# A change to a kernel

A Trainium2 kernel in raw Bass. Each change is traced through the code before it is run; then its result is given, and at the end why.

## The inputs

From the reference program:

~~~python
kernel_name = 'mk_seq_preln_d1_jaxref_r8_8eafc3'
~~~

The reference program's inputs, by name, type and shape:

~~~text
L0_attn_x: float32 [8, 512, 128]
L0_attn_in_proj_w: float32 [256, 128]
L0_attn_conv_w: float32 [128, 8]
L0_attn_conv_b: float32 [128]
L0_attn_x_proj_w: float32 [40, 128]
L0_attn_dt_proj_w: float32 [128, 8]
L0_attn_dt_proj_b: float32 [128]
L0_attn_A_log: float32 [128, 16]
L0_attn_D_param: float32 [128]
L0_attn_out_proj_w: float32 [128, 128]
L0_attn_ln1_g: float32 [128]
L0_attn_ln1_b: float32 [128]
L0_attn_ln2_g: float32 [128]
L0_attn_ln2_b: float32 [128]
L0_attn_w1: float32 [512, 128]
L0_attn_b1: float32 [512]
L0_attn_w2: float32 [128, 512]
L0_attn_b2: float32 [128]
L0_ffn_router_w: float32 [128, 8]
L0_ffn_w1: float32 [8, 128, 256]
L0_ffn_w2: float32 [8, 256, 128]
~~~

## The kernel

This version passes the check below. Parts that the changes do not touch are left out, as marked.

~~~python
import concourse.bass as bass
from concourse import mybir
from contextlib import ExitStack
FP32 = mybir.dt.float32
FP32R = mybir.dt.float32r
BF16 = mybir.dt.bfloat16
ALU = mybir.AluOpType
ACT = mybir.ActivationFunctionType
AX = mybir.AxisListType
NB, T, D = 8, 512, 128
P = 128
NT = T // P
NS = 16
KC = 8
HF = 4
NE, FE = 8, 2
EPS_LN, EPS_TOP = 1e-5, 1e-9
EPS_PAIR = EPS_LN * EPS_LN / (1.0 + EPS_LN)
PAIR_GAIN = (1.0 + EPS_LN) ** -0.5
BCP = 96
BCR = 64
V_CONVB, V_DTB, V_D, V_G1, V_B1, V_G2, V_B2, V_FB, V_ALOG = 0, 1, 2, 3, 4, 5, 6, 7, 11
NV = V_ALOG + NS
R_H, R_B = 4, 3
UNITS = [(b, 0, T) for b in range(NB - 1)] + [(NB - 1, 0, T // 2), (NB - 1, T // 2, T // 2)]
NU = len(UNITS)
FIRST_ROUND, ROUNDS = -2, NU + 3
def length(b):
    return UNITS[b][2]
def blocks(b):
    return UNITS[b][2] // P
def goes_on(b):
    return b < NU and UNITS[b][1] > 0
NORMS, FRONT, SCAN, MIDDLE, EXPERT, TAIL = range(6)
def stages(i):
    out = []
    for b in (i + 2, i + 1, i, i - 1, i - 2, i - 3):
        if not 0 <= b < NU:
            b = None
        out.append(b)
    return out
def rounds(body):
    for i in range(FIRST_ROUND, ROUNDS):
        body(i)
def mamba_moe(nc, x, vecs, in_wT, conv_rows, xbc_wT, xdt_w, dt_wT, out_wT, w1T, w2T, b2, router_w,
              moe_w1, moe_w2, identity, select, tie_limit, out):
    ctx = ExitStack()
    with ctx:
        def sb(name, shape, dt=FP32):
            return ctx.enter_context(nc.sbuf_tensor(name, shape, dt))
        def sem(name):
            return ctx.enter_context(nc.semaphore(name))
        vec = sb("vec", [P, NV])
        inw = sb("inw", [P, 2 * D])
        convw = [sb(f"convw{k}", [P, KC, D], FP32R) for k in range(2)]
        zw = [sb(f"zw{k}", [P, D], FP32R) for k in range(2)]
        xbcw = sb("xbcw", [P, BCP])
        xdtw = sb("xdtw", [8, D])
        dtw = sb("dtw", [8, D])
        deltaw = sb("deltaw", [P, D])
        outw = sb("outw", [P, D])
        f1w = sb("f1w", [P, HF * P])
        f2w = sb("f2w", [P, HF, D])
        b2all = sb("b2all", [P, D])
        rw = sb("rw", [P, NE])
        rwp = [sb(f"rwp{k}", [P, NE], FP32R) for k in range(2)]
        m1wp = [sb(f"m1wp{k}", [P, NE, FE * P], FP32R) for k in range(2)]
        m2w = sb("m2w", [P, NE, FE, D])
        ident = sb("ident", [P, P])
        sel = sb("sel", [BCP, 2 * NS], BF16)
# ... lines 71 to 73 left out
        negA = sb("negA", [P, NS])
        neghalf = sb("neghalf", [P, 2, NT])
        gain1 = sb("gain1", [P, 1])
        xs = sb("xs", [P, NB * T])
        xa = sb("xa", [P, 4 * T])
        xc = sb("xc", [P, 2 * T])
# ... lines 80 to 82 left out
        bc = sb("bc", [BCR, 2 * T], FP32R)
        cw = sb("cw", [P, NB * NT * NE])
        stat = [sb(f"stat{k}", [P, NT, 6]) for k in range(4)]
        mv = [sb(f"mv{k}", [P, NT, 2]) for k in range(4)]
        vare = [sb(f"vare{k}", [P, 3 if k == 0 else 2, NT]) for k in range(4)]
        rstd = [sb(f"rstd{k}", [P, 2 if k == 0 else 1, NT]) for k in range(4)]
        shift = [sb(f"shift{k}", [P, 2 if k == 0 else 1, NT]) for k in range(4)]
        xn1 = sb("xn1", [P, T])
        xnT = [sb(f"xnT{k}", [P, KC - 1 + T], FP32R) for k in range(2)]
        crow = sb("crow", [2 * NS, T])
        reld = sb("reld", [P, T])
# ... lines 94 to 104 left out
        x3T = [sb(f"x3T{k}", [P, T], FP32R) for k in range(2)]
        rmax = sb("rmax", [P, NT])
        rlog = sb("rlog", [P, NT, NE])
        rexp = sb("rexp", [P, NT, NE])
        rsum = sb("rsum", [P, NT])
        pdif = sb("pdif", [P, NT, NE, NE])
        rank = sb("rank", [P, NT, NE])
        topp = sb("topp", [P, NT, NE])
        tsum = sb("tsum", [P, NT])
        tsafe = sb("tsafe", [P, NT])
        tinv = sb("tinv", [P, NT])
        hm = sb("hm", [P, 2 * FE, T])
        ym = sb("ym", [P, 2, T])
        convb = ym[:, :, :].rearrange("p a (k e) -> p (a k) e", e=D)
        convf = hm[:, 0:KC * D // T, :].rearrange("p a (k e) -> p (a k) e", e=D)
        m1w = hid[:, :, :].rearrange("p k (e f) -> p (k e) f", f=FE * P)
        def bank(name):
            return ctx.enter_context(nc.psum_tensor(name, [P, T], FP32))
# ... lines 123 to 131 left out
        gain1_done = sem("gain1_done")
        vare_done = [sem(f"vare_done{k}") for k in range(4)]
        rstd_done = [sem(f"rstd_done{k}") for k in range(4)]
        shift_done = [sem(f"shift_done{k}") for k in range(4)]
        norm_done = [sem(f"norm_done{k}") for k in range(4)]
        t1_mm, xnfull_done, xnhi_done, xnlo_done, conv_mm, xc_done = (
            sem("t1_mm"), sem("xnfull_done"), sem("xnhi_done"), sem("xnlo_done"), sem("conv_mm"), sem("xc_done"))
        convf_done, zw_split = sem("convf_done"), sem("zw_split")
        halohi_done, halolo_done = sem("halohi_done"), sem("halolo_done")
# ... lines 141 to 162 left out
        crows = nc.dram_tensor("crows", (2, NS, T), FP32, kind="Internal").ap()
        def of(t, b):
            at = b % (t.shape[1] // T) * T
            return t[:, at:at + length(b)]
        def xu(b):
            at = UNITS[b][0] * T + UNITS[b][1]
            return xs[:, at:at + length(b)]
        def wide(t, b):
            return t[:, 0:length(b)]
        def weights(b):
            at = b % NB * NT * NE
            return cw[:, at:at + blocks(b) * NE]
        def tok(ap, j):
            return ap[:, j * D:(j + 1) * D]
        def B_bank(b, n):
            return pBC[(b * NS + n) % R_B]
        def state_at(st, m):
            return (st[SCAN], m) if m < NS else (st[FRONT], m - NS)
        def slot_in(st, busy, idle):
            return busy if st[SCAN] is not None else idle
        FRONT_LOADS = 9
        BACK_LOADS = 7
        block = ctx.enter_context(nc.Block())
        xv = x.rearrange("b (j p) d -> p b j d", p=P)
        ov = out.rearrange("b (j p) d -> p b j d", p=P)
        xs4 = xs[:, :].rearrange("p (b j d) -> p b j d", b=NB, j=NT)
        @block.sync
        def _(sp):
# ... lines 191 to 193 left out
            sp.dma_start(inw[:, :], in_wT).then_inc(w_loaded, 16)
            sp.dma_start(convb, conv_rows.unsqueeze(0).broadcast_to([P, KC, D])).then_inc(w_loaded, 16)
            sp.dma_start(xbcw[:, :], xbc_wT).then_inc(w_loaded, 16)
            sp.dma_start(xdtw[:, :], xdt_w).then_inc(w_loaded, 16)
            sp.dma_start(dtw[:, :], dt_wT).then_inc(w_loaded, 16)
            sp.dma_start(sel[:, :], select).then_inc(w_loaded, 16)
            sp.dma_start(tie[:, :], tie_limit).then_inc(w_loaded, 16)
            sp.dma_start(xs4[:, 1:NB], xv[:, 1:NB]).then_inc(xr_loaded, 16)
            sp.dma_start(outw[:, :], out_wT).then_inc(wb_loaded, 16)
            sp.dma_start(f1w[:, :], w1T).then_inc(wb_loaded, 16)
            sp.dma_start(f2w[:, :, :], w2T).then_inc(wb_loaded, 16)
            sp.dma_start(b2all[:, :], b2.broadcast_to([P, D])).then_inc(wb_loaded, 16)
            sp.dma_start(rw[:, :], router_w).then_inc(wb_loaded, 16)
            sp.dma_start(m1w, moe_w1).then_inc(wb_loaded, 16)
            sp.dma_start(m2w[:, :, :, :], moe_w2).then_inc(wb_loaded, 16)
            for i in range(-1, ROUNDS):
                b = i + 1
                if b < NU:
# ... lines 212 to 216 left out
                    for q in range(4):
# ... lines 218 to 221 left out
                        sp.dma_start(hC[:, 4 * q:4 * q + 4, 0:length(b)],
                                     crows[b % 2:b % 2 + 1, 4 * q:4 * q + 4, 0:length(b)].broadcast_to([P, 4, length(b)])).then_inc(C_loaded[q], 16)
                b = i - 3
                if 0 <= b < NU:
                    sp.wait_ge(acc_done, b * NE + NE)
                    batch, j = UNITS[b][0], UNITS[b][1] // P
                    sp.dma_start(ov[:, batch, j:j + blocks(b)], xs4[:, batch, j:j + blocks(b)]).then_inc(stored, 16)
            sp.wait_ge(stored, 16 * NU)
        HIDDEN_AT = [2, 4, 6, 8, 10, 12, 14, 16]
        SILU_AT = [3, 5, 7, 9, 11, 13, 15, 17]
        OUT_AT = [5, 7, 9, 11, 13, 15, 17, 19]
        ACT_WEIGHS = (0, 2, 4, 6)
        WEIGH_AT = [6, 8, 10, 12, 14, 16, 18, 20]
        CONV_AT = (14, 14, 14, 15, 15, 16, 16, 16)
        FFN_AT = (12, 12, 13, 13)
        BANK = dict(t1=0, conv=0, bc=0, delta=0, z=0, h3=0, t3=1, router=1, out=1, t2=1, h0=1, h1=1, h2=1, ffn=1)
        def z_bank(st):
            return slot_in(st, BANK["z"], 1 - BANK["z"])
        def experts_at(slots, n, st):
            for e, slot in enumerate(slots):
                if slot < NS and slot == n and st[EXPERT] is not None:
                    yield st[EXPERT], e
                if slot >= NS and slot - NS == n and st[TAIL] is not None:
                    yield st[TAIL], e
        @block.tensor
        def _(pe):
# ... lines 248 to 255 left out
            def bank_of(st, k):
                return z_bank(st) if turns[k][0] == "z" else turns[k][3]
            def wait_bank(i, k):
                for back in range(1, 2 * len(turns)):
                    j = k - back
                    r = i if j >= 0 else i - 1
                    if r < FIRST_ROUND:
                        return
                    _, _, stage, _, read, per, nth = turns[j % len(turns)]
                    b = stages(r)[stage]
                    if bank_of(stages(r), j % len(turns)) == bank_of(stages(i), k) and b is not None:
                        pe.wait_ge(read, b * per + nth)
                        return
            def transposes(b, dst, src, done):
                for j in range(blocks(b)):
                    last = nc.tensor.transpose(tok(dst, j), tok(src, j), ident[:, :])
                last.then_inc(done, 1)
            pe.wait_ge(w_loaded, 16 * FRONT_LOADS)
            nc.tensor.matmul(pG[0][:, 0:D], xdtw[:, :], dtw[:, :], start=True, stop=True).then_inc(deltaw_mm, 1)
            pe.wait_ge(deltaw_done, 1)
            def product(st, name, b, part):
                pg = pG[z_bank(st) if name == "z" else BANK[name]]
                if name == "router":
                    pe.wait_ge(x3T_done, b + 1)
                    if b == 0:
                        pe.wait_ge(rw_split, 2)
                    for j in range(blocks(b)):
                        for k, (a, w) in enumerate(((0, 0), (0, 1), (1, 0))):
                            last = nc.tensor.matmul(pg[:, j * NE:(j + 1) * NE], x3T[a][:, j * P:(j + 1) * P],
                                                    rwp[w][:, :], start=(k == 0), stop=(k == 2))
                    last.then_inc(router_mm, 1)
                elif name == "out":
                    pe.wait_ge(yg_done, b + 1)
                    for j in range(blocks(b)):
                        last = nc.tensor.matmul(tok(pg, j), ysum[:, j * P:(j + 1) * P], outw[:, :], start=True, stop=True)
                    last.then_inc(out_mm, 1)
                elif name == "t1":
                    pe.wait_ge(norm_done[1], b + 1)
                    transposes(b, pg, xn1, t1_mm)
                elif name == "t2":
                    pe.wait_ge(norm_done[2], b + 1)
                    transposes(b, pg, xn2, t2_mm)
                elif name == "t3":
                    pe.wait_ge(norm_done[3], b + 1)
                    transposes(b, pg, xn2, t3_mm)
                elif name == "conv":
                    if part == 0:
                        pe.wait_ge(xnhi_done, b + 1)
                        if b == 0:
                            pe.wait_ge(convw_done, 2)
                    for k, (w, a) in enumerate(((0, 0), (1, 0), (0, 1))):
                        if part == 0 and k == 2:
                            pe.wait_ge(xnlo_done, b + 1)
                        last = nc.tensor.matmul(wide(pg, b), convw[w][:, part, :], xnT[a][:, part:part + length(b)],
                                                start=(part == 0 and k == 0), stop=(part == KC - 1 and k == 2))
                    if part == KC - 1:
                        last.then_inc(conv_mm, 1)
                elif name == "z":
                    if b == 0:
                        pe.wait_ge(zw_split, 2)
                    for k, (w, a) in enumerate(((0, 0), (1, 0), (0, 1))):
                        last = nc.tensor.matmul(wide(pg, b), zw[w][:, :], xnT[a][:, KC - 1:KC - 1 + length(b)], start=(k == 0), stop=(k == 2))
                    last.then_inc(z_mm, 1)
                elif name == "bc":
                    nc.tensor.matmul(pg[0:BCR, 0:length(b)], xbcw[:, 0:BCR], of(xc, b), start=True, stop=True).then_inc(bc_mm, 1)
                elif name == "delta":
                    pe.wait_ge(xc_done, b + 1)
                    nc.tensor.matmul(wide(pg, b), deltaw[:, :], of(xc, b), start=True, stop=True).then_inc(delta_mm, 1)
                elif name == "ffn":
                    if part >= blocks(b):
                        return
                    if part == 0:
                        pe.wait_ge(hid_done, HF * b + HF)
                    for k in range(HF):
                        last = nc.tensor.matmul(tok(pg, part), hid[:, k, part * P:(part + 1) * P], f2w[:, k, :],
                                                start=(k == 0), stop=(k == HF - 1))
                    if part == blocks(b) - 1:
                        last.then_inc(ffn_mm, 1)
                else:
                    k = int(name[1])
                    if k == 0:
                        pe.wait_ge(x2T_done, b + 1)
                    nc.tensor.matmul(wide(pg, b), f1w[:, k * P:(k + 1) * P], wide(x2T, b), start=True, stop=True).then_inc(hid_mm, 1)
            def broadcast(row, bank, b, done):
                nc.tensor.matmul(wide(bank, b), selr[:, row:row + 1].broadcast_to([BCR, P]), of(bc, b), start=True, stop=True).then_inc(done, 1)
            def broadcast_B(b, n):
                if n == 0:
                    pe.wait_ge(bc_done, b + 1)
                    if b == 0:
                        pe.wait_ge(selr_done, 1)
                if b * NS + n >= R_B:
                    pe.wait_ge(scan_done, b * NS + n - R_B + 1)
                broadcast(n, B_bank(b, n), b, B_mm)
            def expert_hidden(b, e):
                if e == 0:
                    pe.wait_ge(x3T_done, b + 1)
                    if b == 0:
                        pe.wait_ge(m1w_split, 2)
                for f in range(FE):
                    if b * NE + e >= 1:
                        pe.wait_ge(silu_done, b * NE * FE + e * FE + f - 1)
                    for k, (w, a) in enumerate(((0, 0), (1, 0), (0, 1))):
                        last = nc.tensor.matmul(wide(pH[f], b), m1wp[w][:, e, f * P:(f + 1) * P], wide(x3T[a], b),
                                                start=(k == 0), stop=(k == 2))
                    last.then_inc(ehid_mm, 1)
            def expert_out(b, e):
                pe.wait_ge(silu_done, b * NE * FE + e * FE + 2)
                if b * NE + e >= 1:
                    pe.wait_ge(ym_done, b * NE + e)
                for j in range(blocks(b)):
                    for f in range(FE):
                        last = nc.tensor.matmul(tok(pO, j), hm[:, (e % 2) * FE + f, j * P:(j + 1) * P], m2w[:, e, f, :],
                                                start=(f == 0), stop=(f == FE - 1))
                last.then_inc(eout_mm, 1)
            def experts(st, n):
                for b, e in experts_at(HIDDEN_AT, n, st):
                    expert_hidden(b, e)
                for b, e in experts_at(OUT_AT, n, st):
                    expert_out(b, e)
            def body(i):
                st = stages(i)
                if i == 1:
                    pe.wait_ge(wb_loaded, 16 * BACK_LOADS)
                for n in range(NS):
                    b, m = state_at(st, n + 2)
# ... lines 381 to 384 left out
                    for k, (name, slots, stage, *_) in enumerate(turns):
                        for part, slot in enumerate(slots):
                            b = st[stage] if slot < NS else st[stage + 1]
                            if slot % NS == n and b is not None:
                                if part == 0:
                                    wait_bank(i, k)
                                product(st, name, b, part)
                    if not (st[SCAN] is None and n == 2):
                        experts(st, n)
            rounds(body)
        @block.scalar
        def _(act):
# ... lines 397 to 401 left out
            DECAYS_AFTER = {13: (16, 17, 18)}
            def decays_before(i):
                if i == NU - 2:
                    return {4: (12, 13), 5: (14, 15), 14: (19, 20, 21), 15: (22, 23)}
                if i == NU - 1:
                    return {4: (8, 9, 10), 5: (11, 12), 10: (13, 14, 15)}
                return {4: (12, 13), 5: (14, 15), 14: (19, 20, 21, 22, 23), 15: (24, 25, 26, 27)}
            def decay(b, n):
                if n == 0:
                    act.wait_ge(delta_done, b + 1)
                    if b == 0:
                        act.wait_ge(negA_done, 1)
                if b >= 1:
                    act.wait_ge(scan_done, (b - 1) * NS + n + 1)
                nc.scalar.activation(dA[:, n, 0:length(b)], of(delta, b), ACT.Exp,
                                     scale=negA[:, n:n + 1]).then_inc(dA_done, 1)
            def normalise(k, b, dst, src):
                h, q = (0, k) if k < 2 else (k, 0)
                act.wait_ge(shift_done[h], b + 1)
                for j in range(blocks(b)):
                    last = nc.scalar.activation(tok(dst, j), tok(src, j), ACT.Identity,
                                                scale=rstd[h][:, q, j:j + 1], bias=shift[h][:, q, j:j + 1])
                last.then_inc(norm_done[k], 1)
            def weigh(b, e):
                act.wait_ge(eout_mm, b * NE + e + 1)
                if e == 0:
                    act.wait_ge(cw_done, b + 1)
                if b * NE + e >= 2:
                    act.wait_ge(acc_done, b * NE + e - 1)
                w = weights(b)
                for j in range(blocks(b)):
                    last = nc.scalar.activation(tok(ym[:, e % 2, :], j), tok(pO, j), ACT.Copy,
                                                scale=w[:, j * NE + e:j * NE + e + 1])
                last.then_inc(ym_done, 1)
            def body(i):
                st = stages(i)
                norms, front, middle, expert = st[NORMS], st[FRONT], st[MIDDLE], st[EXPERT]
                for n in range(NS):
                    if norms is not None and n == slot_in(st, 7, 11):
                        if norms >= 1:
                            act.wait_ge(xnhi_done, norms)
                            act.wait_ge(xnlo_done, norms)
                        normalise(1, norms, xn1, xu(norms))
                    if norms is not None and n == slot_in(st, 9, 11):
# ... lines 446 to 448 left out
                    if norms is not None and n == 12:
# ... lines 450 to 456 left out
                        else:
                            act.wait_ge(z_mm, norms)
                            act.wait_ge(conv_mm, norms)
                        act.wait_ge(xnfull_done, norms + 1)
                        if goes_on(norms):
                            at = length(norms - 1)
                            nc.scalar.activation(xnT[0][:, 0:KC - 1], xnT[0][:, at:at + KC - 1].bitcast(FP32), ACT.Copy).then_inc(halohi_done, 1)
                            act.wait_ge(halohi_done, sum(goes_on(k) for k in range(norms + 1)))
                        nc.scalar.activation(xnT[0][:, KC - 1:KC - 1 + length(norms)], wide(xn1, norms), ACT.Copy).then_inc(xnhi_done, 1)
                    if expert is not None and n == 1:
                        act.wait_ge(t3_mm, expert + 1)
# ... lines 468 to 470 left out
                    if front is not None and n == 2:
                        act.wait_ge(conv_mm, front + 1)
                        if front >= 2:
                            act.wait_ge(ysum_done, 2 * front - 3)
# ... lines 475 to 510 left out
                    if expert is not None and n == 5:
                        act.wait_ge(rlog_done, expert + 1)
                        nc.scalar.activation(rexp[:, 0:blocks(expert), :], rlog[:, 0:blocks(expert), :], ACT.Exp).then_inc(rexp_done, 1)
                    if middle is not None and n == 5:
                        if middle >= 1:
# ... lines 516 to 546 left out
        def _(dve):
            for part in xnT:
                nc.vector.memset(part[:, 0:KC - 1].bitcast(FP32), 0.0)
            nc.vector.memset(neghalf[:, :, :], -0.5).then_inc(consts_set, 1)
            def split(parts, whole, done):
                nc.vector.tensor_copy(parts[0], whole).then_inc(done, 1)
                dve.wait_ge(done, 1)
                nc.vector.tensor_tensor(parts[1], whole, parts[0].bitcast(FP32), ALU.subtract).then_inc(done, 1)
            def statistics(k, b, src):
                for j in range(blocks(b)):
                    last = nc.vector.bn_stats(stat[k][:, j, :], tok(src, j))
                last.then_inc(stats_done[k], 1)
            def gather(k, b):
                dve.wait_ge(stats_done[k], b + 1)
                if b >= 1:
                    dve.wait_ge(shift_done[k], b)
                for j in range(blocks(b)):
                    last = nc.vector.bn_aggr(mv[k][:, j, :], stat[k][:, j, :])
                last.then_inc(mv_done[k], 1)
            def drive(b, n):
                if n == 0:
                    dve.wait_ge(u_done, b + 1)
                dve.wait_ge(B_mm, b * NS + n + 1)
                nc.vector.tensor_tensor(wide(B_bank(b, n), b), of(u, b), wide(B_bank(b, n), b), ALU.mult).then_inc(dBx_done, 1)
            SUM_AT = 15
            def sum_pairs(b, q):
                a = 4 * q
                dve.wait_ge(hC_done, b * NS + 4 * q + 4)
                if q == 2:
                    dve.wait_ge(quad_added[1], 16 * (b + 1))
                nc.vector.tensor_tensor(hC[:, a:a + 2, 0:length(b)], hC[:, a:a + 2, 0:length(b)], hC[:, a + 2:a + 4, 0:length(b)], ALU.add).then_inc(quad_done, 1)
            def sum_quad(b, q):
                a = 4 * q
                dve.wait_ge(quad_done, 2 * b + q - 1)
                nc.vector.tensor_tensor(hC[:, a, 0:length(b)], hC[:, a, 0:length(b)], hC[:, a + 1, 0:length(b)], ALU.add).then_inc(quarter_done, 1)
            def sum_total(b, q):
                dve.wait_ge(quarter_done, 2 * b + q - 1)
                if q == 2:
                    if b >= 1:
                        dve.wait_ge(out_mm, b)
                    nc.vector.scalar_tensor_tensor(out=wide(ysum, b), in0=of(xc, b), scalar=vec[:, V_D:V_D + 1],
                                                   in1=hC[:, 4 * q, 0:length(b)], op0=ALU.mult, op1=ALU.add).then_inc(ysum_done, 1)
                else:
                    dve.wait_ge(ysum_done, 2 * b + q - 2)
                    nc.vector.tensor_tensor(wide(ysum, b), wide(ysum, b), hC[:, 4 * q, 0:length(b)],
                                            ALU.add).then_inc(ysum_done, 1)
            def router_head(b):
                dve.wait_ge(router_mm, b + 1)
                nt = blocks(b)
                logits = pG[BANK["router"]][:, 0:nt * NE].rearrange("p (j e) -> p j e", j=nt)
                nc.vector.tensor_reduce(rmax[:, 0:nt], logits, AX.X, ALU.max).then_inc(rchain, 1)
                dve.wait_ge(rchain, R_CHAIN * b + 1)
                nc.vector.tensor_tensor(rlog[:, 0:nt, :], logits, rmax[:, 0:nt].unsqueeze(2).broadcast_to([P, nt, NE]),
                                        ALU.subtract).then_inc(rlog_done, 1)
            def router_tail(b):
                count = [1]
                nt = blocks(b)
                def link(op):
                    count[0] += 1
                    op.then_inc(rchain, 1)
                    dve.wait_ge(rchain, R_CHAIN * b + count[0])
                def over_experts(t):
                    return t[:, 0:nt].unsqueeze(2).broadcast_to([P, nt, NE])
                dve.wait_ge(rexp_done, b + 1)
                link(nc.vector.tensor_tensor(pdif[:, 0:nt, :, :], rexp[:, 0:nt, :].unsqueeze(2).broadcast_to([P, nt, NE, NE]),
                                             rexp[:, 0:nt, :].unsqueeze(3).broadcast_to([P, nt, NE, NE]), ALU.subtract))
                before = pdif[:, 0:nt, :, :].rearrange("p t e j -> p t (e j)")
                link(nc.vector.tensor_tensor(before, before,
                                             tie[:, :].unsqueeze(1).broadcast_to([P, nt, NE * NE]), ALU.is_ge))
                nc.vector.tensor_reduce(rsum[:, 0:nt], rexp[:, 0:nt, :], AX.X, ALU.add)
                link(nc.vector.tensor_reduce(rank[:, 0:nt, :], pdif[:, 0:nt, :, :],
                                             AX.X, ALU.add))
                link(nc.vector.scalar_tensor_tensor(out=topp[:, 0:nt, :], in0=rank[:, 0:nt, :], scalar=2.0, in1=rexp[:, 0:nt, :],
                                                    op0=ALU.is_lt, op1=ALU.mult))
                link(nc.vector.tensor_reduce(tsum[:, 0:nt], topp[:, 0:nt, :], AX.X, ALU.add))
                link(nc.vector.scalar_tensor_tensor(out=tsafe[:, 0:nt], in0=rsum[:, 0:nt], scalar=EPS_TOP, in1=tsum[:, 0:nt],
                                                    op0=ALU.mult, op1=ALU.max))
                link(nc.vector.reciprocal(tinv[:, 0:nt], tsafe[:, 0:nt]))
                assert count[0] == R_CHAIN
                nc.vector.tensor_tensor(weights(b).rearrange("p (j e) -> p j e", j=nt), topp[:, 0:nt, :],
                                        over_experts(tinv), ALU.mult).then_inc(cw_done, 1)
            def weigh(b, e):
                dve.wait_ge(eout_mm, b * NE + e + 1)
                if e == 0:
                    dve.wait_ge(cw_done, b + 1)
                if b * NE + e >= 2:
                    dve.wait_ge(acc_done, b * NE + e - 1)
                nt = blocks(b)
                w = weights(b).rearrange("p (j e) -> p j e", j=nt)[:, :, e:e + 1].broadcast_to([P, nt, D])
                nc.vector.tensor_tensor(ym[:, e % 2, 0:length(b)].rearrange("p (j d) -> p j d", j=nt),
                                        wide(pO, b).rearrange("p (j d) -> p j d", j=nt), w, ALU.mult).then_inc(ym_done, 1)
            def body(i):
                st = stages(i)
                norms, front, scan, middle, expert = st[:TAIL]
                for n in range(NS):
# ... lines 642 to 651 left out
                    if scan is not None:
                        dve.wait_ge(dBx_done, scan * NS + n + 1)
                        dve.wait_ge(dA_done, scan * NS + n + 1)
                        if NS * scan + n >= R_H:
                            dve.wait_ge(hC_done, scan * NS + n - R_H + 1)
                        if goes_on(scan):
                            dve.wait_ge(hC_done, (scan - 1) * NS + n + 1)
                        nc.vector.tensor_tensor_scan(hs[:, n % R_H, 0:length(scan)], dA[:, n, 0:length(scan)],
                                                     wide(B_bank(scan, n), scan),
                                                     carry[:, n:n + 1] if goes_on(scan) else 0.0,
                                                     ALU.mult, ALU.add).then_inc(scan_done, 1)
                    if middle is not None and n == 3:
                        gather(2, middle)
# ... lines 665 to 670 left out
                        nc.vector.tensor_tensor(low, pG[BANK["bc"]][2 * NS:BCR, 0:length(front)], low.bitcast(FP32),
                                                ALU.subtract).then_inc(bc_done, 1)
                    for b, e in experts_at(WEIGH_AT, n, st):
                        if e not in ACT_WEIGHS:
                            weigh(b, e)
                    if n == 0 and middle is not None:
                        sum_quad(middle, 2)
                        sum_total(middle, 2)
                        sum_pairs(middle, 3)
                        sum_quad(middle, 3)
                        sum_total(middle, 3)
                    if n == 1 and expert is not None:
                        dve.wait_ge(x3hi_done, expert + 1)
                        nc.vector.tensor_tensor(wide(x3T[1], expert), wide(pG[BANK["t3"]], expert), wide(x3T[0], expert).bitcast(FP32),
                                                ALU.subtract).then_inc(x3T_done, 1)
                    if n == 2 and middle is not None:
                        dve.wait_ge(out_mm, middle + 1)
                        if middle >= 1:
                            dve.wait_ge(xx_done, middle)
                            dve.wait_ge(norm_done[2], middle)
                        nc.vector.tensor_tensor(wide(x1, middle), of(xa, middle), wide(pG[BANK["out"]], middle), ALU.add).then_inc(x1_done, 1)
                    if n == 4:
                        if expert is not None:
                            router_head(expert)
                    if n == slot_in(st, 9, 5) and front is not None:
                        dve.wait_ge(onepd_done, front + 1)
                        dve.wait_ge(lnd_done, front + 1)
                        nc.vector.scalar_tensor_tensor(out=wide(lnd, front), in0=of(delta, front), scalar=-1.0, in1=wide(lnd, front),
                                                       op0=ALU.add, op1=ALU.subtract).then_inc(g_done, 1)
                        dve.wait_ge(g_done, front + 1)
                        dve.wait_ge(limit_done, front + 1)
                        nc.vector.scalar_tensor_tensor(out=wide(lnd, front), in0=wide(lnd, front), scalar=0.0, in1=of(u, front),
                                                       op0=ALU.max, op1=ALU.min).then_inc(glim_done, 1)
                    if n == 3 and norms is not None:
                        if i == FIRST_ROUND:
                            dve.wait_ge(x0_loaded, 16)
                        if i == FIRST_ROUND + 1:
                            dve.wait_ge(xr_loaded, 16)
                        statistics(0, norms, xu(norms))
                    if i == FIRST_ROUND + 1 and n == 12:
                        dve.wait_ge(expA_done, 1)
                        nc.vector.tensor_scalar(negA[:, :], expA[:, :], -1.0, None, ALU.mult).then_inc(negA_done, 1)
                        dve.wait_ge(wb_loaded, 16 * BACK_LOADS)
                        split([w[:, :] for w in rwp], rw[:, :], rw_split)
                        split([w[:, :, :] for w in m1wp], m1w, m1w_split)
                    if i == FIRST_ROUND and n == 6:
                        dve.wait_ge(w_loaded, 16 * FRONT_LOADS)
                        nc.vector.tensor_scalar(gain1[:, :], vec[:, V_G1:V_G1 + 1], PAIR_GAIN, None,
                                                ALU.mult).then_inc(gain1_done, 1)
                        dve.wait_ge(convf_done, 1)
                        split([w[:, :, :] for w in convw], convf, convw_done)
                        split([w[:, :] for w in zw], inw[:, D:2 * D], zw_split)
                    if n == 14 and middle is not None:
                        dve.wait_ge(ffn_mm, middle + 1)
                        dve.wait_ge(xx_done, middle + 1)
                        nc.vector.tensor_tensor(xu(middle), xu(middle), wide(pG[BANK["ffn"]], middle), ALU.add).then_inc(res_done, 1)
                        dve.wait_ge(res_done, middle + 1)
                        statistics(3, middle, xu(middle))
                    if scan is not None and n == SUM_AT:
                        sum_pairs(scan, 2)
            rounds(body)
        @block.gpsimd
        def _(pool):
            pool.wait_ge(consts_set, 1)
            def invert(k, b):
                pool.wait_ge(mv_done[k], b + 1)
                if b >= 1:
                    pool.wait_ge(norm_done[k], b)
                    if k == 0:
                        pool.wait_ge(norm_done[1], b)
                eps = (EPS_LN, EPS_PAIR) if k == 0 else (EPS_LN,)
                for q, e in enumerate(eps):
                    nc.gpsimd.tensor_scalar(vare[k][:, q, :], mv[k][:, :, 1], e, 1.0, ALU.add, ALU.mult)
                nc.gpsimd.tensor_scalar(vare[k][:, len(eps), :], mv[k][:, :, 0], -1.0, 0.0, ALU.mult, ALU.add).then_inc(vare_done[k], 1)
                pool.wait_ge(vare_done[k], b + 1)
                nc.gpsimd.tensor_tensor(rstd[k][:, :, :], vare[k][:, 0:len(eps), :], neghalf[:, 0:len(eps), :], ALU.pow).then_inc(rstd_done[k], 1)
                pool.wait_ge(rstd_done[k], b + 1)
                nc.gpsimd.tensor_tensor(shift[k][:, :, :], rstd[k][:, :, :],
                                        vare[k][:, len(eps), :].unsqueeze(1).broadcast_to([P, len(eps), NT]),
                                        ALU.mult).then_inc(shift_done[k], 1)
            def add_expert(b, e):
                pool.wait_ge(ym_done, b * NE + e + 1)
                if b * NE + e >= 1:
                    pool.wait_ge(acc_done, b * NE + e)
                nc.gpsimd.tensor_tensor(xu(b), xu(b), ym[:, e % 2, 0:length(b)], ALU.add).then_inc(acc_done, 1)
            def body(i):
                st = stages(i)
                norms, front, scan, middle = st[NORMS], st[FRONT], st[SCAN], st[MIDDLE]
                for n in range(NS):
                    if scan is not None:
                        pool.wait_ge(scan_done, scan * NS + n + 1)
                        if n % 4 == 0:
                            pool.wait_ge(C_loaded[n // 4], 16 * (scan + 1))
                        if goes_on(scan + 1):
                            nc.gpsimd.tensor_copy(carry[:, n:n + 1], hs[:, n % R_H, length(scan) - 1:length(scan)])
                        nc.gpsimd.tensor_tensor(hC[:, n, 0:length(scan)], hs[:, n % R_H, 0:length(scan)], hC[:, n, 0:length(scan)],
                                                ALU.mult).then_inc(hC_done, 1)
                        if n in (8, 12):
                            k = n // 4 - 2
                            pool.wait_ge(hC_done, scan * NS + n)
                            if k == 1:
                                pool.wait_ge(quad_added[0], 16 * (scan + 1))
                            nc.gpsimd.dma_start(hC[:, n - 4:n, 0:length(scan)], hC[:, n - 8:n - 4, 0:length(scan)],
                                                accum_op=ALU.add).then_inc(quad_added[k], 16)
                    if n == 0 and middle is not None:
                        pool.wait_ge(ysum_done, 2 * middle + 2)
                        nc.gpsimd.tensor_tensor(wide(ysum, middle), wide(ysum, middle), of(zs, middle), ALU.mult).then_inc(yg_done, 1)
                    if n == 4 and middle is not None:
                        pool.wait_ge(xb_done, middle + 1)
                        nc.gpsimd.tensor_tensor(xu(middle), xu(middle), wide(x1, middle), ALU.add).then_inc(xx_done, 1)
                    if n == 11 and front is not None:
                        pool.wait_ge(norm_done[0], front + 1)
                        pool.wait_ge(norm_done[1], front + 1)
                        if front == 0:
                            pool.wait_ge(wb_loaded, 16 * BACK_LOADS)
                        whole = xu(front).rearrange("p (j d) -> p j d", j=blocks(front))
                        nc.gpsimd.tensor_tensor(whole, whole, b2all[:, :].unsqueeze(1).broadcast_to([P, blocks(front), D]),
                                                ALU.add).then_inc(xb_done, 1)
                    if n == 3 and middle is not None:
                        invert(2, middle)
                    if n == 4 and norms is not None:
                        invert(0, norms)
                        if i == FIRST_ROUND:
                            pool.wait_ge(w_loaded, 16 * FRONT_LOADS)
                            nc.gpsimd.tensor_tensor(convf, inw[:, 0:D].unsqueeze(1).broadcast_to([P, KC, D]),
                                                    convb, ALU.mult).then_inc(convf_done, 1)
                    if n == slot_in(st, 7, 5) and front is not None:
                        pool.wait_ge(expd_done, front + 1)
                        nc.gpsimd.tensor_tensor(of(u, front), wide(expd, front), wide(expd, front), ALU.mult).then_inc(limit_done, 1)
                        nc.gpsimd.tensor_tensor(wide(reld, front), wide(reld, front), wide(expd, front), ALU.add).then_inc(relu_e_done, 1)
                    if n == slot_in(st, 10, 5) and front is not None:
                        pool.wait_ge(glim_done, front + 1)
                        pool.wait_ge(relu_e_done, front + 1)
                        nc.gpsimd.tensor_tensor(of(delta, front), wide(reld, front), wide(lnd, front), ALU.subtract).then_inc(delta_done, 1)
                        pool.wait_ge(delta_done, front + 1)
                        nc.gpsimd.tensor_tensor(of(u, front), of(delta, front), of(xc, front), ALU.mult).then_inc(u_done, 1)
                    if n == 15 and middle is not None:
                        invert(3, middle)
                    for b, e in experts_at(WEIGH_AT, n, st):
                        add_expert(b, e)
                    if n == 12 and norms is not None:
                        pool.wait_ge(xnhi_done, norms + 1)
                        if goes_on(norms):
                            at = length(norms - 1)
                            nc.gpsimd.tensor_copy(xnT[1][:, 0:KC - 1], xnT[1][:, at:at + KC - 1].bitcast(FP32)).then_inc(halolo_done, 1)
                            pool.wait_ge(halolo_done, sum(goes_on(k) for k in range(norms + 1)))
                        top = KC - 1 + length(norms)
                        nc.gpsimd.tensor_tensor(xnT[1][:, KC - 1:top], wide(xn1, norms), xnT[0][:, KC - 1:top].bitcast(FP32),
                                                ALU.subtract).then_inc(xnlo_done, 1)
            rounds(body)
R_CHAIN = 8
def kernel(**inputs):
    import numpy as np
    import ml_dtypes
    import concourse.bacc as bacc
    from concourse.bass_utils import run_bass_kernel_spmd
    a = {k: np.asarray(v) for k, v in inputs.items()}
    g = lambda name: a["L0_attn_" + name]
    columns = [g("conv_b"), g("dt_proj_b"), g("D_param"), g("ln1_g"), g("ln1_b"), g("ln2_g"), g("ln2_b")]
    columns += list(g("b1").reshape(HF, P))
    xp = g("x_proj_w")
    arrays = dict(
        x=g("x"),
        vecs=np.concatenate([np.stack(columns, axis=1), g("A_log")], axis=1),
        in_wT=g("in_proj_w").T,
        conv_rows=g("conv_w").T,
        xbc_wT=np.concatenate([xp[8:40]] * 3, axis=0).T,
        xdt_w=xp[0:8],
        dt_wT=g("dt_proj_w").T,
        out_wT=g("out_proj_w").T,
        w1T=g("w1").T,
        w2T=g("w2").T.reshape(HF, P, D).transpose(1, 0, 2),
        b2=g("b2").reshape(1, D),
        router_w=a["L0_ffn_router_w"],
        moe_w1=a["L0_ffn_w1"].transpose(1, 0, 2),
        moe_w2=a["L0_ffn_w2"].reshape(NE, FE, P, D).transpose(2, 0, 1, 3),
        identity=np.eye(P, dtype=np.float32),
        select=(np.arange(BCP)[:, None] % 32 == np.arange(32)[None, :]).astype(ml_dtypes.bfloat16),
        tie_limit=np.broadcast_to(np.where(np.arange(NE)[None, :] < np.arange(NE)[:, None], np.float32(0),
                                           np.finfo(np.float32).tiny).reshape(1, NE * NE), (P, NE * NE)),
    )
    arrays = {k: np.ascontiguousarray(v) for k, v in arrays.items()}
    nc = bacc.Bacc("TRN2", target_bir_lowering=False, num_devices=1)
    args = [nc.dram_tensor(f"in_{k}", v.shape, mybir.dt.from_np(v.dtype), kind="ExternalInput").ap()
            for k, v in arrays.items()]
    out = nc.dram_tensor("out_0", (NB, T, D), FP32, kind="ExternalOutput").ap()
    mamba_moe(nc, *args, out)
    r = run_bass_kernel_spmd(nc, [{f"in_{k}": v for k, v in arrays.items()}], core_ids=[0])
    return r.results[0]["out_0"]
~~~

## The check

Each version is built for the chip and then run in the instruction-level simulator with its race detector on. The run must end, and the outputs must be finite and agree with the reference within bounds. A version can fail by a data race, a semaphore race, a deadlock, NaN or inf, wrong values, a read of memory that it has not written, or a refusal by the build. The simulator fills memory that was never written with NaN and refuses most reads of bytes that still belong to an earlier tile.

## Change 1, to the kernel above

~~~diff
--- before.py
+++ after.py
@@ -22,7 +22,8 @@
 V_CONVB, V_DTB, V_D, V_G1, V_B1, V_G2, V_B2, V_FB, V_ALOG = 0, 1, 2, 3, 4, 5, 6, 7, 11
 NV = V_ALOG + NS
 R_H, R_B = 4, 3
-UNITS = [(b, 0, T) for b in range(NB - 1)] + [(NB - 1, 0, T // 2), (NB - 1, T // 2, T // 2)]
+UNITS = ([(0, 0, T // 2), (0, T // 2, T // 2)] + [(b, 0, T) for b in range(1, NB - 1)]
+         + [(NB - 1, 0, T // 2), (NB - 1, T // 2, T // 2)])
 NU = len(UNITS)
 FIRST_ROUND, ROUNDS = -2, NU + 3
 def length(b):
@@ -31,6 +32,8 @@
     return UNITS[b][2] // P
 def goes_on(b):
     return b < NU and UNITS[b][1] > 0
+def starts_over(b):
+    return b >= 1 and goes_on(b - 1) and not goes_on(b)
 NORMS, FRONT, SCAN, MIDDLE, EXPERT, TAIL = range(6)
 def stages(i):
     out = []
@@ -301,6 +304,8 @@
                 elif name == "conv":
                     if part == 0:
                         pe.wait_ge(xnhi_done, b + 1)
+                        if starts_over(b):
+                            pe.wait_ge(xnlo_done, b + 1)
                         if b == 0:
                             pe.wait_ge(convw_done, 2)
                     for k, (w, a) in enumerate(((0, 0), (1, 0), (0, 1))):
@@ -704,7 +709,7 @@
                     if n == 3 and norms is not None:
                         if i == FIRST_ROUND:
                             dve.wait_ge(x0_loaded, 16)
-                        if i == FIRST_ROUND + 1:
+                        if UNITS[norms][0] == 1:
                             dve.wait_ge(xr_loaded, 16)
                         statistics(0, norms, xu(norms))
                     if i == FIRST_ROUND + 1 and n == 12:
@@ -738,15 +743,16 @@
                     pool.wait_ge(norm_done[k], b)
                     if k == 0:
                         pool.wait_ge(norm_done[1], b)
+                nt = blocks(b)
                 eps = (EPS_LN, EPS_PAIR) if k == 0 else (EPS_LN,)
                 for q, e in enumerate(eps):
-                    nc.gpsimd.tensor_scalar(vare[k][:, q, :], mv[k][:, :, 1], e, 1.0, ALU.add, ALU.mult)
-                nc.gpsimd.tensor_scalar(vare[k][:, len(eps), :], mv[k][:, :, 0], -1.0, 0.0, ALU.mult, ALU.add).then_inc(vare_done[k], 1)
+                    nc.gpsimd.tensor_scalar(vare[k][:, q, 0:nt], mv[k][:, 0:nt, 1], e, 1.0, ALU.add, ALU.mult)
+                nc.gpsimd.tensor_scalar(vare[k][:, len(eps), 0:nt], mv[k][:, 0:nt, 0], -1.0, 0.0, ALU.mult, ALU.add).then_inc(vare_done[k], 1)
                 pool.wait_ge(vare_done[k], b + 1)
-                nc.gpsimd.tensor_tensor(rstd[k][:, :, :], vare[k][:, 0:len(eps), :], neghalf[:, 0:len(eps), :], ALU.pow).then_inc(rstd_done[k], 1)
+                nc.gpsimd.tensor_tensor(rstd[k][:, :, 0:nt], vare[k][:, 0:len(eps), 0:nt], neghalf[:, 0:len(eps), 0:nt], ALU.pow).then_inc(rstd_done[k], 1)
                 pool.wait_ge(rstd_done[k], b + 1)
-                nc.gpsimd.tensor_tensor(shift[k][:, :, :], rstd[k][:, :, :],
-                                        vare[k][:, len(eps), :].unsqueeze(1).broadcast_to([P, len(eps), NT]),
+                nc.gpsimd.tensor_tensor(shift[k][:, :, 0:nt], rstd[k][:, :, 0:nt],
+                                        vare[k][:, len(eps), 0:nt].unsqueeze(1).broadcast_to([P, len(eps), nt]),
                                         ALU.mult).then_inc(shift_done[k], 1)
             def add_expert(b, e):
                 pool.wait_ge(ym_done, b * NE + e + 1)
@@ -814,6 +820,10 @@
                             at = length(norms - 1)
                             nc.gpsimd.tensor_copy(xnT[1][:, 0:KC - 1], xnT[1][:, at:at + KC - 1].bitcast(FP32)).then_inc(halolo_done, 1)
                             pool.wait_ge(halolo_done, sum(goes_on(k) for k in range(norms + 1)))
+                        if starts_over(norms):
+                            pool.wait_ge(conv_mm, norms)
+                            for part in xnT:
+                                nc.gpsimd.memset(part[:, 0:KC - 1].bitcast(FP32), 0.0)
                         top = KC - 1 + length(norms)
                         nc.gpsimd.tensor_tensor(xnT[1][:, KC - 1:top], wide(xn1, norms), xnT[0][:, KC - 1:top].bitcast(FP32),
                                                 ALU.subtract).then_inc(xnlo_done, 1)
~~~

### Trace

1. The diff, hunk by hunk.
 - `UNITS`: batch 0 becomes two halves. Units 0 = (0,0,256), 1 = (0,256,256), 2..7 = batches 1..6, 8 and 9 = halves of batch 7. `NU` goes from 9 to 10, and every unit index from batch 1 on shifts by one.
 - `starts_over(b)`: new predicate.
 - PE "conv": for `starts_over(b)`, a wait on `xnlo_done` before part 0.
 - DVE: the `xr_loaded` wait is now keyed on `UNITS[norms][0] == 1`.
 - Pool `invert`: `vare`, `mv`, `rstd`, `shift`, `neghalf` are sliced to `0:nt`.
 - Pool at n == 12: a wait on `conv_mm`, then memsets of columns 0:7 of both `xnT` buffers.

2. The predicates. `goes_on` is true for 1 and 9 only, since `UNITS[b][1] > 0` there. `starts_over(2)` has goes_on(1) true and goes_on(2) false, so it is true. `starts_over(8)` needs goes_on(7), which is false. `starts_over(10)` never occurs with a live unit. Only unit 2 starts over.

3. Input arrival. Rounds -2, -1, 0 have norms = 0, 1, 2. Do units 0 and 1 read only batch 0? `xu(1)` starts at 0*512+256 = 256, so columns 256..511, inside batch 0. The sole printed rest load is `xs4[:, 1:NB]`, batches 1 to 7, signalled on `xr_loaded`. Unit 2 reads columns 512..1023, and DVE waits `xr_loaded` in round 0 at n == 3, immediately before `statistics(0, 2, ...)`. ACT's later read follows `shift_done`, which follows those statistics. Pool's addition to `xu` follows `norm_done`. No batch-1 reader escapes the moved wait. The first load is in a left-out line, and its wait `x0_loaded` remains in round -2.

4. `invert` with a short first unit. `gather(0, 0)` writes `mv[0][:, 0:2, :]` only. Would columns 2:4 now be read without having been written? With nt = 2, the tensor_scalar reads `mv[k][:, 0:nt, 1]` and writes `vare[k][:, q, 0:2]`. For k = 0 the pow has shapes [P,2,2] on all three operands; for k > 0 it has [P,1,2]. The mean is broadcast to [P,len(eps),nt], matching `shift`. ACT `normalise` reads column j for j < blocks(b) = 2. Unit 2 has nt = 4 and its gather writes all four columns. `neghalf` is set before `consts_set`. The never-written columns stay unread, and SBUF fp32 operands on Pool keep their kind.

5. Other reads of full width on the first unit. Earlier, short units came last, so a wide read found old finite data; now it would cover never-written bytes. `router_head` uses `0:nt` for `rmax`, `rlog` and logits. `router_tail` uses nt on pdif, rank, topp, tsum, tsafe, tinv and rsum. `rexp` uses `0:blocks(expert)`. The scan, `hC` products, the quad DMA and the sums use `0:length(b)`. PE uses `wide`, `of`, or per-block loops; conv reads `part:part+256`, at most column 262 of the 263 written. The "delta" chain uses `wide` and `of`. No printed wide read remains.

6. Halo for unit 1, round -1. ACT at n == 12 takes the else branch waits `z_mm >= 1`, `conv_mm >= 1` (the branch test is left out), then copies `xnT[0][:, 256:263]` to 0:7. Were the sources written? Unit 0's ACT write covers 7:263, and ACT waited `xnhi_done >= 1` before `normalise(1, 1, ...)`. It then waits `halohi_done >= sum(goes_on(0..1)) = 1`. For unit 9 the sum is 2, matching two increments in all. Pool copies `xnT[1]` likewise after `xnhi_done >= 2`; that increment comes after ACT waited `xnlo_done >= 1`, so Pool's own earlier write is complete too. The initial DVE memsets precede `consts_set`, which Pool waits for at its start, and ACT is behind Pool's `shift_done`. Source and destination columns are disjoint. Ordered.

7. Is conv of unit 0 really finished at that point in program order? CONV_AT ends at slot 16, which is n = 0 of the next round, taken from `st[stage + 1]`. So unit 0's last part is issued in round -1 at n = 0, ahead of ACT's n = 12. The `turns` rows are left out, but unit 1 already had this conv/z wait dependency for the same round, and no PE item in that dependency changes.

8. The reset, round 0, norms = 2. Pool waits `xnhi_done >= 3`, then `conv_mm >= 2`. Unit 1's conv ends at round 0, n = 0, so the increment is reachable. The memsets cover columns 0:7, whose readers are the conv of unit 1 (done by that wait) and none of "z", which starts at `KC - 1`. ACT's unit-2 write covers 7:519 and does not overlap. ACT's earlier halo write is ordered by `xnhi_done`.

9. Does the next `xnlo_done` increment cover the memsets? It sits on the following Pool tensor_tensor. The Trainium skill's "GPSIMD Engine Reference" says an instruction completes after all eight cores finish and each core starts the next after its own share. Thus each core has done its memset share before its share of the signalling subtraction. The warning there concerns reading another core's partitions; none of these operands changes partition. The memsets write through a FP32 bitcast into SBUF, and the page lists memset among Pool operations.

10. PE side for unit 2. Could a first matmul read the old halo of unit 1? `xnhi_done >= 3` alone would allow it, because Pool clears `xnT[0]` later. The added `pe.wait_ge(xnlo_done, b + 1)` requires 3, which arrives after both memsets. It stands before parts and before k = 0. Units 3..8 keep the zero halo, since no one writes it until goes_on(9). ACT's unit-9 halo write then waits `conv_mm >= 9`, so unit 8 has finished reading.

11. Does the new pair of waits close a cycle? Pool n = 12 of round 0 needs `scan_done >= 13` for unit 0; B broadcasts run two slots ahead through `state_at(st, n + 2)`, so PE supplies them before n = 14. PE waits `xnlo_done >= 3` at n = 14, and previously waited for the same value two matmuls later in part 0. Those two matmuls signal nothing. Pool's `conv_mm >= 2` comes from PE's n = 0. No cycle.

12. Carry. In scan 0, Pool has goes_on(1) and copies `hs[:, n % 4, 255:256]` into carry column n, then increments `hC_done`. DVE scan 1 waits `hC_done >= 0*16 + n + 1` and uses it. Scan 2 uses 0.0. In scan 8 Pool writes carry only after `scan_done >= 8*16+n+1`, long after scan 1's reads. Ordered.

13. Shifted counts. `decays_before(NU - 2)`, round 8, has front = 9: slots 19..23 give decays 3..7 after 16..18 give 0..2; round 9 supplies 8..15. In a middle round, 0..11 then 12..15. Both sum to 16. `weights(9)` falls in slot 9 % 8 = 1, last read by unit 1 many rounds before, behind `acc_done`. `weights(8)` uses slot 0. Final store wait is 160 for ten stores of 16. Stores use disjoint blocks: j = 0 and j = 2 in batches 0 and 7. Space does not grow.

14. Weighing. The riskiest access is Pool's clearing of `xnT[0]` beside unit 2's conv; it closes with `pe.wait_ge(xnlo_done, b + 1)` on one side and `pool.wait_ge(conv_mm, norms)` on the other. The NaN columns of `mv` close with `0:nt`. The residual risk is a full-width or unit-numbered line among the parts left out. The forecast is a pass.

Verdict before the run: it passes the check (chance of passing: 88 in 100).

### Result

The version passed the check. It also gave the right result on a Trainium2 chip.

## Why change 1 passed

A near version read memory that it had not written, or went out of bounds:

~~~text
RuntimeError: Attempt to read data for sbuf tensor mv0 (id: 46) accessed memory that's partially uninitialized
~~~

From that version to this one:

~~~diff
--- before.py
+++ after.py
@@ -744,13 +744,14 @@
                     if k == 0:
                         pool.wait_ge(norm_done[1], b)
+                nt = blocks(b)
                 eps = (EPS_LN, EPS_PAIR) if k == 0 else (EPS_LN,)
                 for q, e in enumerate(eps):
-                    nc.gpsimd.tensor_scalar(vare[k][:, q, :], mv[k][:, :, 1], e, 1.0, ALU.add, ALU.mult)
-                nc.gpsimd.tensor_scalar(vare[k][:, len(eps), :], mv[k][:, :, 0], -1.0, 0.0, ALU.mult, ALU.add).then_inc(vare_done[k], 1)
+                    nc.gpsimd.tensor_scalar(vare[k][:, q, 0:nt], mv[k][:, 0:nt, 1], e, 1.0, ALU.add, ALU.mult)
+                nc.gpsimd.tensor_scalar(vare[k][:, len(eps), 0:nt], mv[k][:, 0:nt, 0], -1.0, 0.0, ALU.mult, ALU.add).then_inc(vare_done[k], 1)
                 pool.wait_ge(vare_done[k], b + 1)
-                nc.gpsimd.tensor_tensor(rstd[k][:, :, :], vare[k][:, 0:len(eps), :], neghalf[:, 0:len(eps), :], ALU.pow).then_inc(rstd_done[k], 1)
+                nc.gpsimd.tensor_tensor(rstd[k][:, :, 0:nt], vare[k][:, 0:len(eps), 0:nt], neghalf[:, 0:len(eps), 0:nt], ALU.pow).then_inc(rstd_done[k], 1)
                 pool.wait_ge(rstd_done[k], b + 1)
-                nc.gpsimd.tensor_tensor(shift[k][:, :, :], rstd[k][:, :, :],
-                                        vare[k][:, len(eps), :].unsqueeze(1).broadcast_to([P, len(eps), NT]),
+                nc.gpsimd.tensor_tensor(shift[k][:, :, 0:nt], rstd[k][:, :, 0:nt],
+                                        vare[k][:, len(eps), 0:nt].unsqueeze(1).broadcast_to([P, len(eps), nt]),
                                         ALU.mult).then_inc(shift_done[k], 1)
             def add_expert(b, e):
~~~

The place that could break most easily is the first pass of `invert`. Unit 0 is now 256 tokens long, so `blocks(0)` is 2 and `gather(0, 0)` writes only `mv[0][:, 0:2, :]`. Columns 2 and 3 are not written until unit 2, the first full unit.

The near version reads `mv[k][:, :, 1]` over all four columns in the first round. Its message names `mv0` as "partially uninitialized". The message names no instruction, but the likely one is the first `tensor_scalar` of `invert(0, 0)`. The differing lines slice `mv`, `vare`, `rstd`, `shift` and `neghalf` to `0:nt`, with `nt = blocks(b)`. Writer and reader then cover the same columns, and `normalise` uses only `j` in `range(blocks(b))`.

Before the change, unit 0 had four blocks. All four columns were written first, and the short units at the end read old finite values there. The deciding rule, that reading unwritten memory fails, comes from the check and the message.

By the code, the near version's extra columns feed no output. Its effect on a chip was not run.

The trace in hindsight. Step 4 decided it: it found that `gather(0, 0)` writes `mv[0][:, 0:2, :]` only and closed the read with `0:nt`. Step 5 asked the same of the other printed full-width reads. Step 7 rested on the left-out `turns` rows and ACT branch test, step 11 on the partly left-out broadcast issue, and step 3 on an unseen first load. The pass settles for the checker the doubt in step 14 about left-out full-width lines; the separate chip run gave the right result.

To carry over. When a shorter work unit is moved to the front of a loop, compare every full-width read of a per-unit buffer with what the first unit writes, since earlier full units no longer fill the remainder.
